# A change to a kernel

A Trainium2 kernel in Tile for eight cores. Each change is traced through the code before it is run; then its result is given, and at the end why.

## The inputs

From the reference program:

~~~python
kernel_name = 'mk_macaron_d1_jaxref_r4_8deaf8'
~~~

The reference program's inputs, by name, type and shape, before any split over the cores:

~~~text
L0_attn_h: bfloat16 [2, 2048, 256]
L0_attn_down_w: bfloat16 [64, 256]
L0_attn_up_w: bfloat16 [256, 64]
L0_attn_conv_w: bfloat16 [3, 64, 4]
L0_attn_conv_b: bfloat16 [3, 64]
L0_attn_Wr_w: bfloat16 [3, 64, 64]
L0_attn_Wr_b: bfloat16 [3, 64]
L0_attn_Wi_w: bfloat16 [3, 64, 64]
L0_attn_Wi_b: bfloat16 [3, 64]
L0_attn_log_a: bfloat16 [3, 64]
L0_attn_out_w: bfloat16 [3, 64, 64]
L0_attn_norm_w: bfloat16 [3, 64]
L0_ffn_Wr: bfloat16 [256, 8]
L0_ffn_br: bfloat16 [8]
L0_ffn_ln_g: bfloat16 [256]
L0_ffn_ln_b: bfloat16 [256]
L0_ffn_W1: bfloat16 [8, 256, 1024]
L0_ffn_b1: bfloat16 [8, 1024]
L0_ffn_W2: bfloat16 [8, 1024, 256]
L0_ffn_b2: bfloat16 [8, 256]
~~~

## The kernel

This version passes the check below. Lines that stand in the diff are not repeated here, as marked.

~~~python
# ... lines 1 to 5 stand in the diff
I32 = mybir.dt.int32
A = mybir.AluOpType
AF = mybir.ActivationFunctionType
AX = mybir.AxisListType
ET = mybir.EngineType
G8 = [list(range(8))]
NE, NL, CH, D, F, T = 8, 3, 64, 256, 1024, 512
def input_shard_spec():
    return {"L0_attn_h": (None, ("core_a", "core_b", "hbm"), None)}
def bc(ap, axis, n):
    u = ap.unsqueeze(axis)
    s = list(u.shape)
    s[axis] = n
    return u.to_broadcast(s)
def kernel(tc, ins, outs):
    nc = tc.nc
    out = outs[0]
    h_in = ins["L0_attn_h"]
    V, S, P, PE = nc.vector, nc.scalar, nc.gpsimd, nc.tensor
    I = {k.replace("L0_", ""): v[:] for k, v in ins.items()}
    import contextlib
    with contextlib.ExitStack() as stk:
        cp = stk.enter_context(tc.sbuf_pool(name="cp", bufs=1))
        wk = stk.enter_context(tc.sbuf_pool(name="wk", bufs=2))
        psz = stk.enter_context(tc.psum_pool(name="psz", bufs=3))
        psy = stk.enter_context(tc.psum_pool(name="psy", bufs=2))
        psm = stk.enter_context(tc.psum_pool(name="psm", bufs=3))
        def ct(shape, dt, name):
# ... lines 34 to 73 stand in the diff
        P.memset(ident[:], 0.0)
        P.affine_select(out=ident[:], in_=ident[:], compare_op=A.not_equal, fill=1.0, base=0,
                        pattern=[[-1, 128]], channel_multiplier=1)
        identh = ct([128, 128], F16, "identh")
        P.tensor_copy(identh[:], ident[:])
        tri = ct([128, 128], BF, "tri")
        P.memset(tri[:], 0.0)
        P.affine_select(out=tri[:], in_=tri[:], compare_op=A.is_ge, fill=1.0, base=0,
                        pattern=[[-1, 128]], channel_multiplier=1)
        onesbd = ct([128, 128], BF, "onesbd")
        P.memset(onesbd[:], 0.0)
        P.memset(onesbd[0:64, 0:64], 1.0 / 64)
        P.memset(onesbd[64:128, 64:128], 1.0 / 64)
        iot_i = ct([128, T], I32, "iot_i")
        P.iota(iot_i[:], [[1, T]], base=0, channel_multiplier=0)
        iot = ct([128, T], F16, "iot")
        P.tensor_copy(iot[:], iot_i[:])
        pio_i = ct([128, 4], I32, "pio_i")
        P.iota(pio_i[:], [[128, 4]], base=0, channel_multiplier=1)
        pio = ct([128, 4], F32, "pio")
        P.tensor_copy(pio[:], pio_i[:])
        io8_i = ct([128, NE], I32, "io8_i")
# ... lines 96 to 108 stand in the diff
                PE.transpose(dst_ps[o], i, ident[:n, :n])
        csum_ps = psm.tile([128, 512], F32, name="m")
        for k in range(2):
            PE.matmul(csum_ps[:, :NE], ones[:], wr_sb[:, k, :], start=(k == 0), stop=(k == 1))
        csum = ct([128, NE], F32, "csum")
        V.tensor_copy(csum[:], csum_ps[:, :NE])
        vt_ps = psm.tile([128, 1024], BF, name="m")
        PE.transpose(vt_ps[:, :84], vec[:], ident[:84, :84])
        vT = ct([128, 84], F32, "vT")
        V.tensor_copy(vT[:], vt_ps[:, :84])
        b1c = lambda e, t: vT[:, e * 8 + t:e * 8 + t + 1]
        b2c = lambda e, t: vT[:, 64 + e * 2 + t:64 + e * 2 + t + 1]
        gc = lambda t: vT[:, 80 + t:81 + t]
        bcl = lambda t: vT[:, 82 + t:83 + t]
        def attn_prep():
            dwT = ct([128, 2, CH], BF, "dwT")
            ps = psm.tile([128, 1024], BF, name="m")
            for k in range(2):
                PE.transpose(ps[:, k * CH:k * CH + CH], dwn[:, k * 128:k * 128 + 128], ident[:CH, :CH])
            P_eng = V
            P_eng.tensor_copy(dwT[:], ps[:, :128].rearrange("p (k c) -> p k c", k=2))
            upT = ct([128, D], BF, "upT")
            ps = psm.tile([128, 1024], BF, name="m")
            for k in range(2):
                PE.transpose(ps[:, k * 128:k * 128 + 128], upn[:, k].rearrange("p j c -> p (j c)"), ident[:])
            V.tensor_copy(upT[:], ps[:, :D])
            WT = ct([128, 3, NL, 128], BF, "WT")
            for q in range(3):
                ps = psm.tile([128, 1024], BF, name="m")
                for l in range(NL):
                    PE.transpose(ps[:, l * 128:l * 128 + 128], bdn[:, q, l, :], ident[:])
                V.tensor_copy(WT[:, q], ps[:, :NL * 128].rearrange("p (l c) -> p l c", l=NL))
            ps = psm.tile([128, 1024], BF, name="m")
            PE.transpose(ps[:, :15], avn[:].rearrange("r j c -> r (j c)"), ident[:15, :15])
            av = ct([128, 15], F32, "av")
            V.tensor_copy(av[:], ps[:, :15])
            cb_bf = ct([128, NL], BF, "cb_bf")
            V.tensor_copy(cb_bf[:], av[:, 0:3])
            fw = ct([128, 3, NL, 4, 128], BF, "fw")
            for l in range(NL):
                for q in range(2):
                    P.tensor_tensor(fw[:, q, l], bc(WT[:, q, l, :], 1, 4), bc(cw[:, l, :], 2, 128), op=A.mult)
                P.tensor_tensor(fw[:, 2, l], bc(ident[:], 1, 4), bc(cw[:, l, :], 2, 128), op=A.mult)
            ps = psm.tile([128, 512], F32, name="m")
            for l in range(NL):
                for q in range(2):
                    PE.matmul(ps[:, l * 2 + q:l * 2 + q + 1], WT[:, q, l, :], cb_bf[:, l:l + 1], start=True, stop=True)
            nb = ct([128, NL, 2], F32, "nb")
            V.tensor_tensor(nb[:], ps[:, :6].rearrange("p (l q) -> p l q", q=2),
                            av[:, 3:9].rearrange("p (q l) -> p l q", q=2), op=A.add)
            V.tensor_scalar(nb[:], nb[:], -1.0, None, op0=A.mult)
            la = av[:, 9:12]
            t = [ct([128, NL], F32, f"ls{i}") for i in range(6)]
            V.tensor_scalar(t[0][:], la, -1.0, None, op0=A.mult)
            V.tensor_tensor(t[0][:], t[0][:], la, op=A.min)
            S.activation(t[1][:], t[0][:], AF.Exp)
            V.tensor_scalar(t[2][:], t[1][:], 1.0, None, op0=A.add)
            S.activation(t[3][:], t[2][:], AF.Ln)
            V.tensor_scalar(t[2][:], t[2][:], -1.0, 1e-30, op0=A.add, op1=A.add)
            V.reciprocal(t[2][:], t[2][:])
            V.tensor_scalar(t[3][:], t[3][:], 1e-30, None, op0=A.add)
            V.tensor_tensor(t[3][:], t[3][:], t[2][:], op=A.mult)
# ... lines 171 to 178 stand in the diff
            for c in range(4):
                V.bn_stats(st[:, c, :], x[:, c, :])
# ... lines 181 to 214 stand in the diff
            V.tensor_tensor(key[:], lt_[:], bc(mx[:], 2, NE), op=A.is_ge)
            V.tensor_tensor(key[:], key[:], bc(io8[:], 1, 4), op=A.mult)
            km = ct([128, 4], F32, nm + "km")
            V.tensor_reduce(km[:], key[:], axis=AX.X, op=A.max)
            ol = ct([128, 4, 2, NE], BF, nm + "ol")
            V.tensor_tensor(ol[:, :, 0, :], key[:], bc(km[:], 2, NE), op=A.is_equal)
            V.tensor_tensor(ol[:, :, 1, :], bc(km[:], 2, NE), bc(io8[:], 1, 4), op=A.is_gt)
            cn_ps = psm.tile([128, 2 * NE], F32, name="m")
            for c in range(4):
                PE.matmul(cn_ps[:], ones[:], ol[:, c].rearrange("p a e -> p (a e)"), start=(c == 0), stop=(c == 3))
            ii = ct([1, 2 * NE], I32, nm + "ii")
            V.tensor_scalar(ii[:, :NE], cn_ps[0:1, :NE], 1.0, None, op0=A.max)
            V.tensor_copy(ii[:, NE:], cn_ps[0:1, NE:])
            pos_ps = psm.tile([128, 4, NE], F32, name="m")
            PE.matmul(pos_ps[:], tri[:], ol[:, :, 0, :], start=True, stop=False)
            for s in range(1, 4):
                PE.matmul(pos_ps[:, s:, :], ones[:], ol[:, :4 - s, 0, :], start=False, stop=False)
            for c in range(4):
                PE.matmul(pos_ps[:], ones[:], bc(ol[:, c, 1, :], 1, 4), start=False, stop=(c == 3))
            pm = ct([128, 4, NE], F32, nm + "pm")
# ... lines 235 to 248 stand in the diff
                    PE.matmul(ds_ps[:], xn[:, c, k * 128:k * 128 + 128], Pm[:, c, :], start=(c == 0), stop=(c == 3))
                if k == 0:
                    V.tensor_scalar(xsT[:, k, :512], ds_ps[:], gc(k), bcl(k), op0=A.mult, op1=A.add)
                else:
                    S.activation(xsT[:, k, :512], ds_ps[:], AF.Identity, bias=bcl(k), scale=gc(k))
            slh = ct([128, 4], F16, nm + "slh")
            V.tensor_copy(slh[:], slot[:])
            sb_ps = psm.tile([128, 512], F32, name="m")
            for c in range(4):
                PE.matmul(sb_ps[:, c * 128:c * 128 + 128], slh[:, c:c + 1].to_broadcast([128, 128]), identh[:], start=True, stop=True)
            sb = ct([128, T], F16, "f_sb")
            S.activation(sb[:], sb_ps[:], AF.Copy)
            PT = ct([128, 4, T], BF, "f_PT")
            for st in range(4):
                P.tensor_scalar(PT[:, st, :], sb[:], pio[:, st:st + 1], None, op0=A.is_equal)
            ge = ct([128, 4, NE], F32, nm + "ge")
            V.tensor_tensor(ge[:], lt_[:], bc(mx[:], 2, NE), op=A.subtract)
            S.activation(ge[:], ge[:], AF.Exp)
            gt = ct([128, 4], F32, nm + "gt")
            V.tensor_reduce(gt[:], ge[:], axis=AX.X, op=A.add)
            V.reciprocal(gt[:], gt[:])
            V.tensor_scalar(gt[:], gt[:], 0.5, None, op0=A.mult)
# ... lines 271 to 285 stand in the diff
            def up(e):
                for et, eng in engs.items():
                    eng.move_shape([shp(et, e)], [[(1, vals[et][e])]])
                hT = wk.tile([128, 8, 512], BF, name="hT")
                hts[e] = hT
                xs = wk.tile([128, 2, 512], BF, name="xs")
                V.tensor_copy(xs[:], xsT[:, :, bass.ds(vals[ET.DVE][NE + e], 512)])
                for t in range(8):
                    z = psz.tile([128, 512], F32, name="z")
                    for k in range(2):
                        PE.matmul(z[:].shape_from_register(shp(ET.PE, e)), w1[e][:, k, t * 128:t * 128 + 128],
                                  xs[:, k, :].shape_from_register(shp(ET.PE, e)),
                                  start=(k == 0), stop=(k == 1))
                    if t % 2 == 0:
                        V.tensor_scalar(hT[:, t, :].shape_from_register(shp(ET.DVE, e)),
                                        z[:].shape_from_register(shp(ET.DVE, e)), b1c(e, t), 0.0, op0=A.add, op1=A.max)
                    else:
                        S.activation(hT[:, t, :].shape_from_register(shp(ET.Activation, e)),
                                     z[:].shape_from_register(shp(ET.Activation, e)), AF.Relu, bias=b1c(e, t))
            def down(e):
                hT = hts[e]
                yw = yws[e % 2]
                for k in range(2):
                    y = psy.tile([128, 512], F32, name="y")
                    for t in range(8):
                        PE.matmul(y[:].shape_from_register(shp(ET.PE, e)), w2[e][:, t, k * 128:k * 128 + 128],
                                  hT[:, t, :].shape_from_register(shp(ET.PE, e)), start=(t == 0), stop=(t == 7))
                    if k == 0:
                        V.tensor_scalar(yw[:, k, :].shape_from_register(shp(ET.DVE, e)), y[:].shape_from_register(shp(ET.DVE, e)),
                                        b2c(e, k), None, op0=A.add)
                    else:
                        S.activation(yw[:, k, :].shape_from_register(shp(ET.Activation, e)), y[:].shape_from_register(shp(ET.Activation, e)),
                                     AF.Identity, bias=b2c(e, k))
                V.tensor_copy(ysT[:, :, bass.ds(vals[ET.DVE][NE + e], 512)], yw[:])
            for e in range(NE):
# ... lines 321 to 326 stand in the diff
            for st in range(4):
                for k in range(2):
                    PE.transpose(yt_ps[:, st * 256 + k * 128:st * 256 + k * 128 + 128], ysT[:, k, st * 128:st * 128 + 128], ident[:])
            V.tensor_copy(ys[:, 0:2], yt_ps[:, :512].rearrange("p (s d) -> p s d", s=2))
            S.activation(ys[:, 2:4], yt_ps[:, 512:].rearrange("p (s d) -> p s d", s=2), AF.Copy)
            for c in range(4):
# ... lines 333 to 349 stand in the diff
                PE.transpose(xl_ps[:, k * 512 + c * 128:k * 512 + c * 128 + 128], xl[:, c, k * 128:k * 128 + 128], ident[:])
# ... lines 351 to 438 stand in the diff
~~~

## The check

Each version is built for the chip and then run in the instruction-level simulator with its race detector on. The run must end, and the outputs must be finite and agree with the reference within bounds. A version can fail by a data race, a semaphore race, a deadlock, NaN or inf, wrong values, a read of memory that it has not written, or a refusal by the build. The simulator fills memory that was never written with NaN and refuses most reads of bytes that still belong to an earlier tile. Tile gives a tile its slot at its first write; tiles of one tag take their slots in the order in which the code first writes them, while other ready work may be reordered; a deadlock over slots is found when the kernel is built.

## Change 1, to the kernel above

~~~diff
--- before.py
+++ after.py
@@ -1,5 +1,7 @@
 from concourse import mybir
 import concourse.bass as bass
+from concourse.libnrt import PhysicalAddress, get_dma_mask_from_physical, logical_to_physical_core_id
+NOSYNC = mybir.DependencyInfo(mybir.DependencyClass.NoSync, mybir.DependencyReason.DATA)
 BF = mybir.dt.bfloat16
 F16 = mybir.dt.float16
 F32 = mybir.dt.float32
@@ -34,40 +36,44 @@
             return cp.tile(shape, dt, name=name)
         S.preload_act_table_set("natural_log_exp_and_others")
         pid = nc.vector.partition_id()
+        ld = nc.sync.dma_start
         x_in = ct([128, 4, D], BF, "x_in")
-        nc.sync.dma_start(out=x_in[:], in_=h_in.rearrange("b (c p) d -> p (b c) d", p=128))
+        ld(out=x_in[:], in_=h_in.rearrange("b (c p) d -> p (b c) d", p=128))
         wr_sb = ct([128, 2, NE], BF, "wr_sb")
-        nc.scalar.dma_start(out=wr_sb[:], in_=I["ffn_Wr"].rearrange("(k p) e -> p k e", p=128))
+        ld(out=wr_sb[:], in_=I["ffn_Wr"].rearrange("(k p) e -> p k e", p=128))
         br_sb = ct([128, NE], BF, "br_sb")
-        nc.scalar.dma_start(out=br_sb[:], in_=I["ffn_br"].partition_broadcast(128))
+        ld(out=br_sb[:], in_=I["ffn_br"].partition_broadcast(128))
         vec = ct([84, 128], BF, "vec")
-        nc.scalar.dma_start(out=vec[0:64, :], in_=I["ffn_b1"].rearrange("e (t p) -> (e t) p", p=128))
-        nc.scalar.dma_start(out=vec[64:80, :], in_=I["ffn_b2"].rearrange("e (t p) -> (e t) p", p=128))
-        nc.scalar.dma_start(out=vec[80:82, :], in_=I["ffn_ln_g"].rearrange("(t p) -> t p", p=128))
-        nc.scalar.dma_start(out=vec[82:84, :], in_=I["ffn_ln_b"].rearrange("(t p) -> t p", p=128))
+        ld(out=vec[0:64, :], in_=I["ffn_b1"].rearrange("e (t p) -> (e t) p", p=128))
+        ld(out=vec[64:80, :], in_=I["ffn_b2"].rearrange("e (t p) -> (e t) p", p=128))
+        ld(out=vec[80:82, :], in_=I["ffn_ln_g"].rearrange("(t p) -> t p", p=128))
+        ld(out=vec[82:84, :], in_=I["ffn_ln_b"].rearrange("(t p) -> t p", p=128))
         w1 = [ct([128, 2, F], BF, f"w1_{e}") for e in range(NE)]
         w2 = [ct([128, 8, D], BF, f"w2_{e}") for e in range(NE)]
-        for e in range(NE):
-            nc.sync.dma_start(out=w1[e][:], in_=I["ffn_W1"][e].rearrange("(k p) f -> p k f", p=128))
-            nc.sync.dma_start(out=w2[e][:], in_=I["ffn_W2"][e].rearrange("(k p) d -> p k d", p=128))
+        def ld_expert(e):
+            ld(out=w1[e][:], in_=I["ffn_W1"][e].rearrange("(k p) f -> p k f", p=128))
+            ld(out=w2[e][:], in_=I["ffn_W2"][e].rearrange("(k p) d -> p k d", p=128))
+        for e in range(4):
+            ld_expert(e)
         dwn = ct([CH, D], BF, "dwn")
-        nc.scalar.dma_start(out=dwn[:], in_=I["attn_down_w"])
+        ld(out=dwn[:], in_=I["attn_down_w"])
         upn = ct([128, 2, 2, CH], BF, "upn")
         for j in range(2):
-            nc.scalar.dma_start(out=upn[:, :, j, :], in_=I["attn_up_w"].rearrange("(k p) c -> p k c", p=128))
+            ld(out=upn[:, :, j, :], in_=I["attn_up_w"].rearrange("(k p) c -> p k c", p=128))
         bdn = ct([128, 3, NL, 128], BF, "bdn")
         P.memset(bdn[:], 0.0)
         for q, nm in enumerate(("attn_Wr_w", "attn_Wi_w", "attn_out_w")):
             for j in range(2):
-                nc.scalar.dma_start(out=bdn[64 * j:64 * j + 64, q, :, 64 * j:64 * j + 64],
-                                    in_=I[nm].rearrange("l o i -> o l i"))
+                ld(out=bdn[64 * j:64 * j + 64, q, :, 64 * j:64 * j + 64], in_=I[nm].rearrange("l o i -> o l i"))
         cw = ct([128, NL, 4], BF, "cw")
         for j in range(2):
-            nc.scalar.dma_start(out=cw[64 * j:64 * j + 64], in_=I["attn_conv_w"].rearrange("l c k -> c l k"))
+            ld(out=cw[64 * j:64 * j + 64], in_=I["attn_conv_w"].rearrange("l c k -> c l k"))
         avn = ct([15, 2, CH], BF, "avn")
         for q, nm in enumerate(("attn_conv_b", "attn_Wr_b", "attn_Wi_b", "attn_log_a", "attn_norm_w")):
             for j in range(2):
-                nc.scalar.dma_start(out=avn[3 * q:3 * q + 3, j, :], in_=I[nm])
+                ld(out=avn[3 * q:3 * q + 3, j, :], in_=I[nm])
+        for e in range(4, NE):
+            ld_expert(e)
         ones = ct([128, 128], BF, "ones")
         P.memset(ones[:], 1.0)
         ident = ct([128, 128], BF, "ident")
@@ -96,13 +102,22 @@
         P.iota(io8_i[:], [[-1, NE]], base=8, channel_multiplier=0)
         io8 = ct([128, NE], F32, "io8")
         P.tensor_copy(io8[:], io8_i[:])
-        cst = ct([128, 4], F32, "cst")
-        P.memset(cst[:, 0:1], 1e-5)
-        P.memset(cst[:, 1:2], 1e-10)
-        P.memset(cst[:, 2:3], 1e-6)
-        P.memset(cst[:, 3:4], 1.0)
         zer = ct([128, 256], F32, "zer")
         P.memset(zer[:], 0.0)
+        g0 = ct([128, 9, 3], BF, "g0")
+        P.memset(g0[:, 0, :], 0.0)
+        gs = [ct([128, 9, 6], F32, f"g{l}") for l in range(NL)]
+        Sxs = [ct([128, 10], F32, f"Sx{l}") for l in range(NL)]
+        for l in range(NL):
+            P.memset(gs[l][:, 0, :], 0.0)
+            P.memset(Sxs[l][:, 0:2], 0.0)
+        xsT = ct([128, 2, 1024], BF, "f_xsT")
+        P.memset(xsT[:, :, 512:], 0.0)
+        ysT = ct([128, 2, 1024], BF, "f_ysT")
+        yws = [ct([128, 2, 512], BF, f"f_yw{j}") for j in range(2)]
+        for j in range(2):
+            P.memset(yws[j][:], 0.0)
+        ev = [ct([128, 8, D], BF, f"ev{c}") for c in range(4)]
         def transposes(dst_ps, srcs):
             for o, i in srcs:
                 n = i.shape[0]
@@ -171,8 +186,21 @@
             V.tensor_tensor(t[3][:], t[3][:], t[1][:], op=A.mult)
             V.tensor_scalar(t[4][:], la, 0.0, None, op0=A.min)
             V.tensor_tensor(t[4][:], t[4][:], t[3][:], op=A.subtract)
-            V.tensor_scalar(t[5][:], t[4][:], 8.0, None, op0=A.mult)
-            return dict(dwT=dwT, upT=upT, WT=WT, fw=fw, nb=nb, ca=t[5], cb=av[:, 0:3], nw=av[:, 12:15])
+            V.tensor_scalar(t[5][:], t[4][:], -8.0, 1e-19, op0=A.mult, op1=A.max)
+            S.activation(t[5][:], t[5][:], AF.Ln)
+            uw_ps = psm.tile([128, 512], F32, name="m")
+            for k in range(2):
+                PE.matmul(uw_ps[:, :NE], upn[:, k].rearrange("p j c -> p (j c)"), wr_sb[:, k, :], start=(k == 0), stop=(k == 1))
+            for k in range(2):
+                PE.matmul(uw_ps[:, NE:NE + 1], upn[:, k].rearrange("p j c -> p (j c)"), ones[:, 0:1], start=(k == 0), stop=(k == 1))
+            usum = ct([128, 1], F32, "usum")
+            V.tensor_scalar(usum[:], uw_ps[:, NE:NE + 1], 1.0 / D, None, op0=A.mult)
+            UW = ct([128, NE + 1], BF, "UW")
+            ucs = ct([128, NE], F32, "ucs")
+            V.tensor_scalar(ucs[:], csum[:], usum[:, 0:1], None, op0=A.mult)
+            V.tensor_tensor(UW[:, :NE], uw_ps[:, :NE], ucs[:], op=A.subtract)
+            V.tensor_copy(UW[:, NE:], usum[:])
+            return dict(dwT=dwT, upT=upT, WT=WT, fw=fw, nb=nb, lca=t[5], cb=av[:, 0:3], nw=av[:, 12:15], UW=UW)
         def ln_stats(x, nm):
             st = ct([128, 4, 6], F32, nm + "st")
             mv = ct([128, 4, 2], F32, nm + "mv")
@@ -181,34 +209,14 @@
             for c in range(4):
                 V.bn_aggr(mv[:, c, :], st[:, c, :])
             return mv
-        def rstd_of(mv, nm, scale, bias_ap):
+        def rstd_of(var, nm, scale, bias, pw=-0.5):
             r = ct([128, 4], F32, nm)
-            S.activation(r[:], mv[:, :, 1], AF.Ln, bias=bias_ap, scale=scale)
-            S.activation(r[:], r[:], AF.Exp, scale=-0.5)
+            S.activation(r[:], var, AF.Ln, bias=bias, scale=scale)
+            S.activation(r[:], r[:], AF.Exp, scale=pw)
             return r
         reg_reason = "token counts and their prefix sums, at most 512 by construction"
-        def ffn(x, xb, n, res_dtype, out_tile, final_cb):
+        def ffn(n, lt_, xn, r2, x, outs_, mid_cb, final_cb):
             nm = f"f{n}_"
-            xt_ps = psm.tile([128, 1024], BF, name="m")
-            for k in range(2):
-                for c in range(4):
-                    PE.transpose(xt_ps[:, k * 512 + c * 128:k * 512 + c * 128 + 128], xb[:, c, k * 128:k * 128 + 128], ident[:])
-            xT = ct([128, 2, T], BF, "f_xT")
-            S.activation(xT[:, 0], xt_ps[:, :512], AF.Copy)
-            S.activation(xT[:, 1], xt_ps[:, 512:], AF.Copy)
-            mv = ln_stats(x, nm)
-            r1 = rstd_of(mv, nm + "r1", 1.0, cst[:, 0:1])
-            r2 = rstd_of(mv, nm + "r2", 1.0 + 1e-5, cst[:, 1:2])
-            lg_ps = psm.tile([128, 4, NE], F32, name="m")
-            for c in range(4):
-                for k in range(2):
-                    PE.matmul(lg_ps[:, c, :], xT[:, k, c * 128:c * 128 + 128], wr_sb[:, k, :], start=(k == 0), stop=(k == 1))
-            lt_ = ct([128, 4, NE], F32, nm + "l")
-            tmp = ct([128, 4, NE], F32, nm + "tmp")
-            V.tensor_tensor(tmp[:], bc(csum[:], 1, 4), bc(mv[:, :, 0], 2, NE), op=A.mult)
-            V.tensor_tensor(tmp[:], lg_ps[:], tmp[:], op=A.subtract)
-            V.tensor_tensor(tmp[:], tmp[:], bc(r1[:], 2, NE), op=A.mult)
-            V.tensor_tensor(lt_[:], tmp[:], bc(br_sb[:], 1, 4), op=A.add)
             mx = ct([128, 4], F32, nm + "mx")
             V.tensor_reduce(mx[:], lt_[:], axis=AX.X, op=A.max)
             key = ct([128, 4, NE], F32, nm + "key")
@@ -235,14 +243,9 @@
             V.tensor_tensor(pm[:], pos_ps[:], ol[:, :, 0, :], op=A.mult)
             slot = ct([128, 4], F32, nm + "slot")
             V.tensor_reduce(slot[:], pm[:], axis=AX.X, op=A.add)
-            xn = ct([128, 4, D], BF, "f_xn")
-            for c in range(4):
-                V.tensor_scalar(xn[:, c, :], x[:, c, :], mv[:, c, 0:1], r2[:, c:c + 1], op0=A.subtract, op1=A.mult)
             Pm = ct([128, 4, T], BF, "f_P")
             for c in range(4):
-                V.tensor_scalar(Pm[:, c, :], iot[:], slot[:, c:c + 1], None, op0=A.is_equal)
-            xsT = ct([128, 2, 1024], BF, "f_xsT")
-            P.memset(xsT[:, :, 512:], 0.0)
+                lastP = V.tensor_scalar(Pm[:, c, :], iot[:], slot[:, c:c + 1], r2[:, c:c + 1], op0=A.is_equal, op1=A.mult)
             for k in range(2):
                 ds_ps = psz.tile([128, 512], F32, name="z")
                 for c in range(4):
@@ -271,15 +274,14 @@
             engs = {ET.PE: PE, ET.Activation: S, ET.DVE: V}
             vals = {}
             for et, eng in engs.items():
-                _, vv = nc.values_load_multi_w_load_instructions(
+                li, vv = nc.values_load_multi_w_load_instructions(
                     ii[0:1, :], engines=[et], min_val=0, max_val=512,
                     skip_runtime_bounds_check_because=reg_reason)
                 vals[et] = vv
-            ysT = ct([128, 2, 1024], BF, "f_ysT")
+                if et == ET.DVE:
+                    for q in li:
+                        tc.add_manual_dep(getattr(q, "ins", q), lastP.ins.name, NOSYNC, reason="P first")
             hts = {}
-            yws = [ct([128, 2, 512], BF, f"f_yw{j}") for j in range(2)]
-            for j in range(2):
-                P.memset(yws[j][:], 0.0)
             def shp(et, e):
                 r = engs[et].shape_register(n * NE + e)
                 return r
@@ -321,6 +323,8 @@
                 up(e)
                 if e > 0:
                     down(e - 1)
+                if e == 4 and mid_cb is not None:
+                    mid_cb()
             down(NE - 1)
             ys = ct([128, 4, D], BF, "f_ys")
             yt_ps = psm.tile([128, 1024], BF, name="m")
@@ -333,17 +337,57 @@
                 cb_ps = psy.tile([128, 512], F32, name="y")
                 for st in range(4):
                     PE.matmul(cb_ps[:, :D], PT[:, st, c * 128:c * 128 + 128], ys[:, st, :], start=(st == 0), stop=(st == 3))
-                V.scalar_tensor_tensor(out_tile[:, c, :], cb_ps[:, :D], gt[:, c:c + 1], x[:, c, :], op0=A.mult, op1=A.add)
+                V.scalar_tensor_tensor(outs_[c], cb_ps[:, :D], gt[:, c:c + 1], x[:, c, :], op0=A.mult, op1=A.add)
                 if final_cb is not None:
                     final_cb(c)
+        def logits(raw_minus_mean, r1, nm):
+            l_ = ct([128, 4, NE], F32, nm + "l")
+            V.tensor_tensor(l_[:], raw_minus_mean[:], bc(r1[:], 2, NE), op=A.mult)
+            V.tensor_tensor(l_[:], l_[:], bc(br_sb[:], 1, 4), op=A.add)
+            return l_
+        xt_ps = psm.tile([128, 1024], BF, name="m")
+        for k in range(2):
+            for c in range(4):
+                PE.transpose(xt_ps[:, k * 512 + c * 128:k * 512 + c * 128 + 128], x_in[:, c, k * 128:k * 128 + 128], ident[:])
+        xT = ct([128, 2, T], BF, "f_xT")
+        S.activation(xT[:, 0], xt_ps[:, :512], AF.Copy)
+        S.activation(xT[:, 1], xt_ps[:, 512:], AF.Copy)
+        mv = ln_stats(x_in, "f0_")
+        r1 = rstd_of(mv[:, :, 1], "f0_r1", 1.0, 1e-5)
+        r2 = rstd_of(mv[:, :, 1], "f0_r2", 1.0 + 1e-5, 1e-10)
+        lg_ps = psm.tile([128, 4, NE], F32, name="m")
+        for c in range(4):
+            for k in range(2):
+                PE.matmul(lg_ps[:, c, :], xT[:, k, c * 128:c * 128 + 128], wr_sb[:, k, :], start=(k == 0), stop=(k == 1))
+        tmp = ct([128, 4, NE], F32, "f0_tmp")
+        V.tensor_tensor(tmp[:], bc(csum[:], 1, 4), bc(mv[:, :, 0], 2, NE), op=A.mult)
+        V.tensor_tensor(tmp[:], lg_ps[:], tmp[:], op=A.subtract)
+        xn = ct([128, 4, D], BF, "f_xn")
+        nmn = ct([128, 4], F32, "f0_nm")
+        V.tensor_scalar(nmn[:], mv[:, :, 0], -1.0, None, op0=A.mult)
+        for c in range(4):
+            S.activation(xn[:, c, :], x_in[:, c, :], AF.Identity, bias=nmn[:, c:c + 1])
         x1 = ct([128, 4, D], F32, "x1")
-        ffn(x_in, x_in, 0, F32, x1, None)
-        W = attn_prep()
-        mv = ln_stats(x1, "a")
-        ra = rstd_of(mv, "ra", 1.0, cst[:, 0:1])
+        W = {}
+        sta = ct([128, 4, 6], F32, "ast")
+        mva = ct([128, 4, 2], F32, "amv")
+        def x1_done(c):
+            V.bn_stats(sta[:, c, :], x1[:, c, :])
+        ffn(0, logits(tmp, r1, "f0_"), xn, r2, x_in, [x1[:, c, :] for c in range(4)],
+            lambda: W.update(attn_prep()), x1_done)
+        for c in range(4):
+            P.memset(ev[c][:, 1:8, :], 0.0)
+        for c in range(4):
+            V.bn_aggr(mva[:, c, :], sta[:, c, :])
+        ra = rstd_of(mva[:, :, 1], "ra", 1.0, 1e-5)
+        nma = ct([128, 4], F32, "nma")
+        V.scalar_tensor_tensor(nma[:], mva[:, :, 0], -1.0, ra[:], op0=A.mult, op1=A.mult)
         xl = ct([128, 4, D], BF, "xl")
         for c in range(4):
-            V.tensor_scalar(xl[:, c, :], x1[:, c, :], mv[:, c, 0:1], ra[:, c:c + 1], op0=A.subtract, op1=A.mult)
+            if c % 2 == 0:
+                V.tensor_scalar(xl[:, c, :], x1[:, c, :], mva[:, c, 0:1], ra[:, c:c + 1], op0=A.subtract, op1=A.mult)
+            else:
+                S.activation(xl[:, c, :], x1[:, c, :], AF.Identity, bias=nma[:, c:c + 1], scale=ra[:, c:c + 1])
         xl_ps = psm.tile([128, 1024], BF, name="m")
         for k in range(2):
             for c in range(4):
@@ -351,88 +395,135 @@
         xlT = ct([128, 2, T], BF, "xlT")
         S.activation(xlT[:, 0], xl_ps[:, :512], AF.Copy)
         V.tensor_copy(xlT[:, 1], xl_ps[:, 512:])
-        x0_ps = psm.tile([128, 512], F32, name="m")
+        x0_ps = psy.tile([128, 512], F32, name="y")
         for b in range(2):
             for k in range(2):
                 PE.matmul(x0_ps[64 * b:64 * b + 64, :256], W["dwT"][:, k, :], xlT[:, k, b * 256:b * 256 + 256], start=(k == 0), stop=(k == 1))
         X = wk.tile([128, 259], BF, name="X")
-        g0 = ct([128, 9, 3], BF, "g0")
-        P.memset(g0[:, 0, :], 0.0)
         V.tensor_copy(X[:, 3:259], x0_ps[:, :256])
         with tc.collective(replica_groups=G8, shared_outs=[g0[:, 1:9, :]], sems=1) as cc:
             (recv,) = cc.sems
             inc = cc.remote_dma_broadcast_einops(g0[:, 1:9, :], X[:, 256:259], remote_sem=recv, repeat="R p f -> S p R f")
             cc.wait_inc(recv, inc, acquire=[g0[:, 1:9, :]])
         V.tensor_copy(X[:, 0:3], g0[:, bass.ds(pid, 1), :].squeeze(1))
+        sda = rstd_of(mva[:, :, 1], "sda", 1.0, 1e-5, 0.5)
+        lb_ps = psm.tile([128, 4, NE], F32, name="m")
+        for c in range(4):
+            for k in range(2):
+                PE.matmul(lb_ps[:, c, :], xlT[:, k, c * 128:c * 128 + 128], wr_sb[:, k, :], start=(k == 0), stop=(k == 1))
+        lbase = ct([128, 4, NE], F32, "lbase")
+        V.tensor_tensor(lbase[:], lb_ps[:], bc(sda[:], 2, NE), op=A.mult)
         for l in range(NL):
-            zz = psz.tile([128, 512], F32, name="z")
-            for q in range(2):
+            zr = psz.tile([128, 512], F32, name="z")
+            zi = psz.tile([128, 512], F32, name="z")
+            zc = psz.tile([128, 512], F32, name="z")
+            for q, z in ((0, zr), (1, zi), (2, zc)):
                 for k in range(4):
-                    PE.matmul(zz[:, q * 256:q * 256 + 256], W["fw"][:, q, l, k, :], X[:, k:k + 256], start=(k == 0), stop=(k == 3))
-            xc = psz.tile([128, 512], F32, name="z")
-            for k in range(4):
-                PE.matmul(xc[:, :256], W["fw"][:, 2, l, k, :], X[:, k:k + 256], start=(k == 0), stop=(k == 3))
-            ee = wk.tile([128, 512], F32, name="ee")
-            for q in range(2):
-                S.activation(ee[:, q * 256:q * 256 + 256], zz[:, q * 256:q * 256 + 256], AF.Exp, bias=W["nb"][:, l, q:q + 1], scale=-1.0)
-            V.tensor_scalar(ee[:], ee[:], 1e19, None, op0=A.min)
-            S.activation(ee[:], ee[:], AF.Ln, bias=cst[:, 3:4])
-            r = wk.tile([128, 256], F32, name="r")
-            S.activation(r[:], ee[:, :256], AF.Exp, scale=-1.0)
+                    PE.matmul(z[:, :256], W["fw"][:, q, l, k, :], X[:, k:k + 256], start=(k == 0), stop=(k == 3))
+            er = wk.tile([128, 256], F32, name="er")
+            ei = wk.tile([128, 256], F32, name="ei")
+            S.activation(er[:], zr[:, :256], AF.Exp, bias=W["nb"][:, l, 0:1], scale=-1.0)
+            V.tensor_scalar(er[:], er[:], 1e19, None, op0=A.min)
+            S.activation(ei[:], zi[:, :256], AF.Exp, bias=W["nb"][:, l, 1:2], scale=-1.0)
+            V.tensor_scalar(ei[:], ei[:], 1e19, None, op0=A.min)
+            S.activation(er[:], er[:], AF.Ln, bias=1.0)
+            u = wk.tile([128, 256], F32, name="u")
+            S.activation(u[:], er[:], AF.Exp, scale=-1.0, bias=W["lca"][:, l:l + 1])
+            q_ = wk.tile([128, 256], F32, name="q_")
+            S.activation(q_[:], u[:], AF.Exp, scale=-2.0)
+            V.tensor_scalar(q_[:], q_[:], -1.0, -1e-19, op0=A.add, op1=A.min)
             a = wk.tile([128, 256], F32, name="a")
-            S.activation(a[:], r[:], AF.Exp, scale=W["ca"][:, l:l + 1])
-            q_ = wk.tile([128, 256], F32, name="q_")
-            V.scalar_tensor_tensor(q_[:], a[:], -1.0, a[:], op0=A.mult, op1=A.mult)
-            V.tensor_scalar(q_[:], q_[:], 1.0, 1e-30, op0=A.add, op1=A.max)
-            S.activation(q_[:], q_[:], AF.Ln)
-            HA = wk.tile([128, 2, 256], F32, name="HA")
-            V.tensor_tensor_scan(HA[:, 1, :], a[:], zer[:], 1.0, op0=A.mult, op1=A.add)
-            V.scalar_tensor_tensor(q_[:], q_[:], 0.5, ee[:, 256:], op0=A.mult, op1=A.subtract)
-            S.activation(q_[:], q_[:], AF.Exp)
-            V.scalar_tensor_tensor(q_[:], xc[:, :256], W["cb"][:, l:l + 1], q_[:], op0=A.add, op1=A.mult)
-            V.tensor_tensor_scan(HA[:, 0, :], a[:], q_[:], 0.0, op0=A.mult, op1=A.add)
-            snd = wk.tile([128, 6], F32, name="snd")
-            V.tensor_copy(snd[:].rearrange("p (a f) -> p a f", a=2), HA[:, :, 253:256])
-            g = wk.tile([128, 9, 6], F32, name=f"g{l}")
-            P.memset(g[:, 0, :], 0.0)
+            S.activation(a[:], u[:], AF.Exp, scale=-1.0)
+            S.activation(ei[:], ei[:], AF.Ln, bias=1.0)
+            S.activation(ei[:], ei[:], AF.Exp, scale=-1.0)
+            S.activation(q_[:], q_[:], AF.Ln, scale=-1.0)
+            S.activation(q_[:], q_[:], AF.Exp, scale=0.5)
+            Ac = wk.tile([128, 256], F32, name="Ac")
+            HA = wk.tile([128, 259], F32, name="HA")
+            V.tensor_tensor_scan(Ac[:], a[:], zer[:], 1.0, op0=A.mult, op1=A.add)
+            V.tensor_copy(HA[:, 256:259], Ac[:, 253:256])
+            Ab = wk.tile([128, 256], BF, name="Ab")
+            P.tensor_copy(Ab[:], Ac[:])
+            ix = wk.tile([128, 256], F32, name="ix")
+            V.scalar_tensor_tensor(ix[:], zc[:, :256], W["cb"][:, l:l + 1], ei[:], op0=A.add, op1=A.mult)
+            V.tensor_tensor(ix[:], ix[:], q_[:], op=A.mult)
+            V.tensor_tensor_scan(HA[:, 0:256], a[:], ix[:], 0.0, op0=A.mult, op1=A.add)
+            g, Sx = gs[l], Sxs[l]
             with tc.collective(replica_groups=G8, shared_outs=[g[:, 1:9, :]], sems=1) as cc:
                 (recv,) = cc.sems
-                inc = cc.remote_dma_broadcast_einops(g[:, 1:9, :], snd[:], remote_sem=recv, repeat="R p f -> S p R f")
+                inc = cc.remote_dma_broadcast_einops(g[:, 1:9, :], HA[:, 253:259], remote_sem=recv, repeat="R p f -> S p R f")
                 cc.wait_inc(recv, inc, acquire=[g[:, 1:9, :]])
-            Sx = wk.tile([128, 10], F32, name="Sx")
-            P.memset(Sx[:, 0:2], 0.0)
+            Hb = wk.tile([128, 256], BF, name="Hb")
+            S.activation(Hb[:], HA[:, 0:256], AF.Copy)
+            wo = W["WT"][:, 2, l, :]
+            y = psy.tile([128, 512], F32, name="y")
+            PE.matmul(y[:, 3:259], wo, Hb[:], start=True, stop=False)
             V.tensor_tensor_scan(Sx[:, 2:10], g[:, 1:9, 5], g[:, 1:9, 2], 0.0, op0=A.mult, op1=A.add)
-            HB = wk.tile([128, 259], BF, name="HB")
             gk = g[:, bass.ds(pid, 1), :].squeeze(1)
-            V.scalar_tensor_tensor(HB[:, 0:3], gk[:, 3:6], Sx[:, bass.ds(pid, 1)], gk[:, 0:3], op0=A.mult, op1=A.add)
-            V.scalar_tensor_tensor(HB[:, 3:259], HA[:, 1, :], Sx[:, bass.ds(pid + 1, 1)], HA[:, 0, :], op0=A.mult, op1=A.add)
-            y = psy.tile([128, 512], F32, name="y")
-            PE.matmul(y[:, :259], W["WT"][:, 2, l, :], HB[:], start=True, stop=True)
+            woc = wk.tile([128, 128], BF, name="woc")
+            V.tensor_scalar(woc[:], wo, Sx[:, bass.ds(pid + 1, 1)], None, op0=A.mult)
+            Hh = wk.tile([128, 3], BF, name="Hh")
+            V.scalar_tensor_tensor(Hh[:], gk[:, 3:6], Sx[:, bass.ds(pid, 1)], gk[:, 0:3], op0=A.mult, op1=A.add)
+            PE.matmul(y[:, 3:259], woc[:], Ab[:], start=False, stop=True)
+            PE.matmul(y[:, 0:3], wo, Hh[:], start=True, stop=True)
             sq = wk.tile([128, 259], BF, name="sq")
-            S.activation(sq[:], y[:, :259], AF.Square)
             ss = psy.tile([128, 512], F32, name="y")
-            PE.matmul(ss[:, :259], onesbd[:], sq[:], start=True, stop=True)
             rs = wk.tile([128, 259], F32, name="rs")
-            S.activation(rs[:], ss[:, :259], AF.Ln, bias=cst[:, 2:3])
-            S.activation(rs[:], rs[:], AF.Exp, scale=-0.5)
             X = wk.tile([128, 259], BF, name="X")
-            V.scalar_tensor_tensor(X[:], y[:, :259], W["nw"][:, l:l + 1], rs[:], op0=A.mult, op1=A.mult)
+            hv = ((131, 259), (0, 131))
+            for lo, hi in hv:
+                S.activation(sq[:, lo:hi], y[:, lo:hi], AF.Square)
+                PE.matmul(ss[:, lo:hi], onesbd[:], sq[:, lo:hi], start=True, stop=True)
+            for lo, hi in hv:
+                S.activation(rs[:, lo:hi], ss[:, lo:hi], AF.Ln, bias=1e-6)
+                S.activation(rs[:, lo:hi], rs[:, lo:hi], AF.Exp, scale=-0.5)
+                V.scalar_tensor_tensor(X[:, lo:hi], y[:, lo:hi], W["nw"][:, l:l + 1], rs[:, lo:hi], op0=A.mult, op1=A.mult)
         x2 = ct([128, 4, D], F32, "x2")
-        x2b = ct([128, 4, D], BF, "x2b")
+        lg2 = [psm.tile([128, 2, NE + 1], F32, name="m") for _ in range(2)]
         for c in range(4):
             b, hf = divmod(c, 2)
-            en = psy.tile([128, 512], F32, name="y")
-            PE.matmul(en[:, :D], X[64 * b:64 * b + 64, 3 + hf * 128:3 + hf * 128 + 128], W["upT"][64 * b:64 * b + 64, :], start=True, stop=True)
-            V.tensor_tensor(x2[:, c, :], en[:, :D], x1[:, c, :], op=A.add)
-            S.activation(x2b[:, c, :], x2[:, c, :], AF.Copy)
-        xo = ct([128, 4, D], BF, "xo")
-        ev = ct([128, 4, 8, D], BF, "ev")
-        def final(c):
+            PE.matmul(lg2[b][:, hf, :], X[64 * b:64 * b + 64, 3 + hf * 128:3 + hf * 128 + 128], W["UW"][64 * b:64 * b + 64, :], start=True, stop=True)
+        m2n = ct([128, 4], F32, "m2n")
+        for b in range(2):
+            V.scalar_tensor_tensor(m2n[:, 2 * b:2 * b + 2], lg2[b][:, :, NE], -1.0, mva[:, 2 * b:2 * b + 2, 0], op0=A.mult, op1=A.subtract)
+        xn2 = ct([128, 4, D], BF, "xn2")
+        vs = ct([128, 4], F32, "vs")
+        sj = ct([128, D], BF, "sj")
+        ens = [psy.tile([128, 512], F32, name="y") for _ in range(2)]
+        for c in range(4):
             b, hf = divmod(c, 2)
-            with tc.collective(replica_groups=G8, shared_outs=[ev[:, c]], sems=1) as cc:
-                (recv,) = cc.sems
-                inc = cc.remote_dma_broadcast_einops(ev[:, c], xo[:, c, :], remote_sem=recv, repeat="R p f -> S p R f")
-                cc.wait_inc(recv, inc, acquire=[ev[:, c]])
+            en = ens[b][:, hf * 256:hf * 256 + 256]
+            PE.matmul(en, X[64 * b:64 * b + 64, 3 + hf * 128:3 + hf * 128 + 128], W["upT"][64 * b:64 * b + 64, :], start=True, stop=True)
+            V.scalar_tensor_tensor(x2[:, c, :], en, m2n[:, c:c + 1], x1[:, c, :], op0=A.add, op1=A.add)
+            S.activation(sj[:], x2[:, c, :], AF.Square, accum_out=vs[:, c:c + 1])
+            P.tensor_copy(xn2[:, c, :], x2[:, c, :])
+        r1 = rstd_of(vs[:], "f1_r1", 1.0 / D, 1e-5)
+        r2 = rstd_of(vs[:], "f1_r2", (1.0 + 1e-5) / D, 1e-10)
+        tmp2 = ct([128, 4, NE], F32, "f1_tmp")
+        for b in range(2):
+            V.tensor_tensor(tmp2[:, 2 * b:2 * b + 2], lg2[b][:, :, :NE], lbase[:, 2 * b:2 * b + 2], op=A.add)
+        def residual():
+            for c in range(4):
+                P.tensor_scalar(x2[:, c, :], x2[:, c, :], m2n[:, c:c + 1], None, op0=A.subtract)
+        ffn(1, logits(tmp2, r1, "f1_"), xn2, r2, x2, [ev[c][:, 0, :] for c in range(4)], residual, None)
+        with tc.collective(replica_groups=G8, shared_outs=[t[:, 1:8, :] for t in ev], sems=4) as cc:
+            for arm in tc.SwitchCoreId([ET.Pool], n=128):
+                rank = arm.logical % 8
+                if rank == 0:
+                    total = 0
+                    for r in range(1, 8):
+                        src = logical_to_physical_core_id(arm.logical + r, 0)
+                        total += bin(get_dma_mask_from_physical(src, int(arm))).count("1")
+                    cc.wait_entry_barrier(synchronizes=[])
+                    for c in range(4):
+                        cc.wait_inc(cc.sems[c], total, acquire=[ev[c][:, 1:8, :]])
+                else:
+                    dst = PhysicalAddress.from_phys(logical_to_physical_core_id(arm.logical - rank, 0), node_id=0)
+                    mask = get_dma_mask_from_physical(int(arm), dst.phys)
+                    for c in range(4):
+                        cc.remote_dma(ev[c][:, rank, :], ev[c][:, 0, :], remote_sem=cc.sems[c],
+                                      pid=dst.pnc, routing_id=dst.rid, dma_engine_mask=mask)
+        for c in range(4):
+            b, hf = divmod(c, 2)
             eng = nc.sync if c % 2 == 0 else nc.scalar
-            eng.dma_start(out=out[b].rearrange("(r h p) d -> h p r d", h=2, p=128)[hf], in_=ev[:, c])
-        ffn(x2, x2b, 1, BF, xo, final)
+            eng.dma_start(out=out[b].rearrange("(r h p) d -> h p r d", h=2, p=128)[hf], in_=ev[c][:])
~~~

### Trace

1. The hunks, in order.
- Imports: `PhysicalAddress`, mask helpers, `NOSYNC`.
- Loads: all issued from SP; experts 4 to 7 load last.
- Constants: `cst` is gone; `g0`, `gs`, `Sxs`, `xsT`, `ysT`, `yws` and four `ev` tiles are hoisted.
- `attn_prep`: `lca` replaces `ca`; adds `uw_ps`, `usum`, `UW`.
- `rstd_of`: takes float biases and a power.
- `ffn`: takes logits, unscaled `xn` and `r2`; `Pm` carries `r2`; manual edge on the DVE register loads; `mid_cb` at e == 4.
- Layer 0: LN, logits and `xn` move outside.
- Attention: three `z` banks, `er/ei/u`, two-part `y`, 259-wide `HA`, split halves.
- `x2`: centred, with `lg2`, `ens`, `vs`; output gathered to rank 0 over four semaphores.

2. Does a removed `cst` read survive? The uses were columns 0 to 3 in `rstd_of` calls, `ee`'s Ln and `rs`. They become `1e-5`, `1e-10`, `bias=1.0` and `bias=1e-6`. The Trainium skill's ScalarE page says that scale and bias may be immediates or per-partition pointers, so the hardware form is legal. How the builder makes a float bias is not printed.

3. Hoisted buffers. `xsT[:, :, 512:]` is zeroed once, and both calls write only `:512`, so the tail stays zero. `yws` are zeroed once; in the second call they hold finite values from the first. `ysT` takes 512 columns per expert from its prefix offset, starting at 0, so columns 0:512 are written before the transposes, and later experts overwrite earlier tails in order. No unwritten byte is read.

4. `Pm = (iot == slot) * r2`: both pointer scalars are F32, so they have the same dtype, as one instruction requires. Tokens lie on partitions in `Pm` and `r2`, so the dispatch gives `(x - mean) * r2`, the same quantity as before. `PT` is built separately by `is_equal`, so the combine is not scaled.

5. Manual edge: each DVE load is placed after `lastP`. `lastP` needs `slot`, `iot` and `r2`, none of which come from the register values. No cycle forms.

6. `mid_cb` in call 0 runs `attn_prep` after `down(3)`. It takes `m` slots in turn from three; each is evacuated by V instructions. `csum`, `ones`, `wr_sb` and `upn` are written earlier. `W` is filled before its first use, `W["dwT"]`. The two `uw_ps` groups (columns 0:8, then 8) run one after the other, so the second `start=True` clears bits only after the first group ends.

7. Gate algebra. `lca = ln(max(-8*t4, 1e-19))`; `u = exp(-ln(1+e) + lca)` is r times the positive decay, so `a = exp(-u)`. `q_ = min(exp(-2u) - 1, -1e-19)` is negative; `Ln` with `scale=-1.0` sees at least 1e-19, finite. Then `exp(0.5 *)` is the square root of 1 - a². `ix = (zc + cb) * ei * q_` matches the old product. No NaN source appears.

8. PSUM in the loop. `zr`, `zi`, `zc` fill exactly three `z` slots; the next trip's `zr` waits for `er`'s Exp, which needs nothing later. `y` and `ss` fill two `y` slots. `x0_ps` is a single `y` tile read into `X` before. No slot cycle.

9. The split `y`: `y[:, 3:259]` start, then `woc`/`Ab` with `start=False`, then `y[:, 0:3]` with `start=True`. Could the third clear the bits before the second? All three are TensorE writes to one tile's bank, kept in queue order as written, and the third stands after the second, so only bits are cleared and the sums stay. `sq` reads afterwards. The two `ss` halves have no accumulation.

10. Carry: `HA[:, 253:259]` holds three last h values and three last A values. `g[..., 2]` and `g[..., 5]` are h and A, as `snd` had them. Rank 0 reads `Sx[1]` = 0; rank 3 reads `Sx[4]`, the state after rank 2; rank 7 reads `Sx[8]`. `woc` scales rows of `wo` by contraction partition, equal to scaling `Ab`. The bounds hold: `pid + 1` is at most 8 of 10 columns.

11. `X` halves 131:259 and 0:131 cover 259. The old `X` keeps its slot until the convolutions finish; with two buffers the new one fits.

12. `lg2[b]` and `ens[b]`: row tiles start at partitions 0 and 64. Unordered TensorE writes from different row tiles of one tiling mode into one bank and quadrant would collide, but each `b` has its own tile, hence its own bank. `lg2` takes two `m` slots after `lb_ps`; they are freed by `tmp2` before `cn_ps` needs them. `ens` take both `y` slots and are freed by the `x2` instructions.

13. Mean algebra: `m2n = -mean(up X) - mean(x1)`. `lbase` is `(x1 - m)@Wr`, because `sda` undoes `ra`; `UW` is `upᵀWr - usum*csum`. Their sum is the centred logit. `vs/D` is the variance of centred `x2`. `residual` subtracts `m2n` at e == 4, after the readers `sj` and `xn2` in program order, before the combine reads `x`. The true residual is restored.

14. Space: `ev` keeps 4 × 4096 = 16384 B. Dropped `ee`, `r` and the wide `HA` offset most new 1 KiB tiles. Growth is small.

15. Gather. Rank 0 waits on each `cc.sems[c]` for `total`, the summed mask bits of seven sources; sender r uses the mask of the same pair, into `ev[c][:, rank, :]`. The destinations are disjoint and there is one semaphore per chunk. Could the zero memset land over remote data? `ev[c][:, 1:8, :]` is in `shared_outs`, and the memset is traced before the collective, so entry covers it. Rank 0 calls `wait_entry_barrier`; whether the senders' `remote_dma` waits by itself is builder behaviour that is not printed.

16. Ranks 1 to 7 now store zeros for the other rows. If every core's `out` were compared, that would be wrong values. The printed check does not say which core's copy counts; the memset shows finite filler was intended there.

17. Weighing: no printed line gives a certain fault. The riskiest access is the remote write into rank 0's `ev`, closed by `shared_outs=[t[:, 1:8, :] for t in ev]` and `acquire=[ev[c][:, 1:8, :]]`. The remaining doubts are the outputs of ranks 1 to 7 and the float biases. The forecast is a pass.

Verdict before the run: it passes the check (chance of passing: 70 in 100).

### Result

The version passed the check.

## Why change 1 passed

A near version read memory that it had not written, or went out of bounds:

~~~text
concourse.bass_interp.WorkerFailure: Worker process crashed during simulation: 3 (exit code 1), 4 (exit code 1)
Worker 3 raised RuntimeError: Attempt to read data for sbuf tensor ev0_235 (id: 54) accessed memory that's partially uninitialized
(The other workers' errors are in this exception's `raised`, and on stderr.)
~~~

From that version to this one:

~~~diff
--- before.py
+++ after.py
@@ -377,4 +377,6 @@
             lambda: W.update(attn_prep()), x1_done)
         for c in range(4):
+            P.memset(ev[c][:, 1:8, :], 0.0)
+        for c in range(4):
             V.bn_aggr(mva[:, c, :], sta[:, c, :])
         ra = rstd_of(mva[:, :, 1], "ra", 1.0, 1e-5)
~~~

The easiest place to break was the final store on ranks 1 to 7. The output is now gathered to rank 0 only: in the `else` arm a sender issues `cc.remote_dma(ev[c][:, rank, :], ev[c][:, 0, :], ...)`, and nothing arrives in its own `ev[c][:, 1:8, :]`. Yet every core runs `eng.dma_start(..., in_=ev[c][:])`, which reads all eight rows. `ffn` writes only row 0 there.

The line that keeps this right is `P.memset(ev[c][:, 1:8, :], 0.0)`, placed before the collective. The near version lacks exactly this line. Its message says that a worker's read of `ev0_235` met partly uninitialized memory; the read is the store of `ev[0]`, since the only other read of that tile, the send, takes row 0, which `ffn` has written. Workers 3 and 4 are listed as crashed. That a read of memory the version has not written fails is in the check's text.

On rank 0 the seven rows are filled by the senders. `cc.wait_inc(cc.sems[c], total, acquire=[ev[c][:, 1:8, :]])` executes nothing by default, but it makes this core's later store of `ev[c]` wait for the count.

The trace in hindsight. Step 15 names the memset and sets it against remote writes; step 16 says ranks 1 to 7 "now store zeros for the other rows", which is the deciding fact. Step 17 names rank 0's acquire as the closing line and not the memset, so the unwritten read was only half drawn out.

Step 14, "ev keeps 4 × 4096 = 16384 B", recounts correctly: 8 × 256 × 2 = 4096 per tile.

Steps 2, 15 and 16 rested on unprinted behaviour: float biases, whether senders wait at entry, and whose `out` is compared. The pass settles that these doubts do not fail the check. The senders' entry order on a chip is not run.

To carry over. When an all-to-all broadcast becomes a gather to one core, check that every other core still writes each byte that its unchanged store reads, here by a memset before the collective.
